# A change to a kernel

A Trainium2 kernel in raw Bass. Each change is traced through the code before it is run; then its result is given, and at the end why.

## The inputs

From the reference program:

~~~python
kernel_name = 'mk_gnn_resnorm_d2_gnn_r8_336cfc'
_drawn_inputs = setup_inputs
def setup_inputs(seed: int=0):
    np.random.seed(seed)
    _w = jnp.asarray
    def _rec_inputs():
        import jax
        import jax.numpy as jnp
        _gk = jax.random.key(seed)
        x = -0.000202 + 1 * jax.random.normal(jax.random.fold_in(_gk, 1), (12500, 64), jnp.float32)
        src = jax.random.randint(jax.random.fold_in(_gk, 2), (400000,), 0, 12500, jnp.int32)
        dst = jnp.minimum((12500 * jax.random.uniform(jax.random.fold_in(_gk, 3), (400000,)) ** 2.0).astype(jnp.int32), 99999)
        _o = jnp.argsort(dst, stable=True)
        src = src[_o]
        dst = dst[_o]
        edge_attr_64 = -2.25437e-05 + 0.999858 * jax.random.normal(jax.random.fold_in(_gk, 12), (400000, 64), jnp.float32)
        edge_type_32 = jax.random.randint(jax.random.fold_in(_gk, 13), (400000,), 0, 32, jnp.int32)
        return (x, src, dst, edge_attr_64, edge_type_32)
    x, src, dst, edge_attr_64, edge_type_32 = _rec_inputs()
    def _L0_gnn_setup():
        import jax, jax.numpy as jnp
        import numpy as np
        NEG_SLOPE = 0.01
        N, E, D, R = (12500, 125000, 64, 32)
        key = jax.random.key(seed)
        ks = jax.random.split(key, 8)
        return {'nfeat': jax.random.normal(ks[0], (N, D), dtype=jnp.float32), 'efeat': jax.random.normal(ks[1], (E, D), dtype=jnp.float32), 'src': jax.random.randint(ks[2], (E,), 0, N, dtype=jnp.int32), 'dst': jax.random.randint(ks[3], (E,), 0, N, dtype=jnp.int32), 'etype': jax.random.randint(ks[4], (E,), 0, R, dtype=jnp.int32), 'relation_weight': jax.random.normal(ks[5], (R, D, D), dtype=jnp.float32) * 0.05, 'res_w1': jax.random.normal(ks[6], (D, D), dtype=jnp.float32) * 0.05, 'res_w2': jax.random.normal(ks[7], (D, D), dtype=jnp.float32) * 0.05}
    _L0_gnn_all = _L0_gnn_setup()
    _L0_gnn_in = {k: v for k, v in _L0_gnn_all.items() if k in ('relation_weight', 'res_w1', 'res_w2')}
    del _L0_gnn_all
    def _L1_gnn_setup():
        import jax, jax.numpy as jnp
        import numpy as np
        key = jax.random.key(seed)
        k1, k2, k3 = jax.random.split(key, 3)
        N_SRC, N_DST, E, D = (12500, 12500, 200000, 64)
        h = jax.random.normal(k1, (N_SRC, D), dtype=jnp.float32)
        src_idx = jax.random.randint(k2, (E,), 0, N_SRC, dtype=jnp.int32)
        dst_idx = jax.random.randint(k3, (E,), 0, N_DST, dtype=jnp.int32)
        return {'h': h, 'src_idx': src_idx, 'dst_idx': dst_idx, 'num_src': N_SRC, 'num_dst': N_DST}
    _L1_gnn_all = _L1_gnn_setup()
    _L1_gnn_in = {k: v for k, v in _L1_gnn_all.items() if k in ()}
    del _L1_gnn_all
    return {'x': x, 'src': src, 'dst': dst, 'edge_attr_64': edge_attr_64, 'edge_type_32': edge_type_32, 'L0_gnn_relation_weight': _L0_gnn_in['relation_weight'], 'L0_gnn_res_w1': _L0_gnn_in['res_w1'], 'L0_gnn_res_w2': _L0_gnn_in['res_w2']}
def setup_inputs(seed=0):
    import zlib
    import numpy as np
    out = dict(_drawn_inputs(seed))
    spreads = {}
    factors = {}
    for name, (base, spread) in spreads.items():
        noise = np.random.default_rng([zlib.crc32(name.encode()), seed]).standard_normal(out[name].shape)
        drawn = base * np.exp(spread * noise) if base else spread * noise
        out[name] = jnp.asarray(drawn.astype(out[name].dtype))
    for name, factor in factors.items():
        out[name] = (out[name] * factor).astype(out[name].dtype)
    return out
~~~

## The kernel

This version passes the check below. Parts that the changes do not touch are left out, as marked.

~~~python
import concourse.bass as bass
from concourse import mybir
from contextlib import ExitStack
F32 = mybir.dt.float32
BF16 = mybir.dt.bfloat16
I32 = mybir.dt.int32
U8 = mybir.dt.uint8
ALU = mybir.AluOpType
ACT = mybir.ActivationFunctionType
AX = mybir.AxisListType
P = 128
N, E, D, R = 12500, 400000, 64, 32
T = E // P
G = 25
CHUNKS = T // G
PAIRS = CHUNKS // 2
NB = -(-N // P)
NPAD = NB * P
TAILROWS = N - (NB - 1) * P
GB = 7
GROUPS = NB // GB
PB = 2 * GB
W = D + 1
RW = D + 2
BIG = 1.0e30
EPS = 1.0e-5
SLOPE = 0.01
PAIR_ROWS = R // 2
# ... lines 29 to 41 stand in the diff
MADE = "made by the program itself, in these bounds"
assert T * P == E and NB * P >= N and G * CHUNKS == T and GB * GROUPS == NB and GROUPS % 2 == 0
assert KEYS == P and BLOCKS * K >= STEPS and FAR % 5 == 0 and FAR % 2 == 1 and PER % 2 == 0
def later(count):
    return not (isinstance(count, int) and count == 0)
def in_rows(v, rows, n):
    flat = v if len(v.shape) == 2 else v.rearrange("p w t -> p (w t)")
    return flat[:, 0:rows * (1 + n)].rearrange("p (w t) -> p w t", t=1 + n)
class Steps:
    def __init__(self, engine, sem):
        self.engine, self.sem, self.base, self.n = engine, sem, 0, 0
    def at(self, base):
        self.base, self.n = base, 0
    def then(self, instruction):
        self.n += 1
        instruction.then_inc(self.sem, 1)
        self.engine.wait_ge(self.sem, self.base + self.n)
def node_gathers(pool, pool_past, link_sem, idx, rows, rows_in, table):
    def gather(g, s):
        pool.wait_ge(link_sem, g + 1)
        pool.sem_inc(pool_past, 1)
        for b in range(GB):
            pool.indirect_dma_start(out=rows[:, s, b, :], out_offset=None, in_=table,
                                    in_offset=bass.IndirectOffsetOnAxis(ap=idx[:, s, b:b + 1], axis=0)).then_inc(rows_in[s], 16)
    with pool.Fori(0, GROUPS // 2) as i:
        gather(2 * i, 0)
        gather(2 * i + 1, 1)
def wide_of(v, n=D):
    return v.unsqueeze(2).to_broadcast([P, v.shape[1], n])
def attention_nodes(nc, sb, ps, sem, res_w1, res_w2, x, xs, ident, iota_row, pool_past, node_end, valid, key, tail,
                    count_s, sums0, ytab):
    with ExitStack() as c:
        DEEP = 4
        landed = sb(c, "landed_n", [P, DEEP, GB, RW])
        rows = sb(c, "rows_n", [P, PB, RW])
        mask = sb(c, "mask_n", [P, GROUPS // 2, PB * P])
        shifted = sb(c, "shifted_n", [P, GROUPS // 2])
        carry = sb(c, "carry_n", [P, PB, RW])
        carry_max = sb(c, "carry_max", [P, PB])
        no_edge = sb(c, "no_edge", [P, NB])
        ex_in = sb(c, "ex_in_n", [P, 2, PB])
        most = sb(c, "most", [P, PB])
        both = sb(c, "both", [P, PB, 2, D])
        bothT = sb(c, "bothT", [P, 2, GB, P])
        part = sb(c, "part", [P, 2, PB, D])
        z = sb(c, "z", [P, PB, D])
        sq = sb(c, "sq", [P, PB, D])
        y = sb(c, "y", [P, 2, PB, D])
        eps = sb(c, "eps", [P, 1])
        spare = sb(c, "spare", [P, 2])
        rstd = sb(c, "rstd", [P, PB])
        w_raw = sb(c, "w_raw", [D, 2, D])
        wT = sb(c, "wT", [P, D])
        BANK = 512
        ps_c = ps(c, "ps_c", [P, 2, BANK])
        ps_t = [ps(c, f"ps_t{k}", [P, 4, P]) for k in range(2)]
        ps_o = [ps(c, f"ps_o{k}", [P, 2, BANK]) for k in range(2)]
        ps_w = ps_c[:, 0, 0:D]
        ex = ps_t[1][:, 3, 0:2 * PB].rearrange("p (k b) -> p k b", k=2)
        den = ps_t[1][:, 3, 2 * PB:3 * PB]
        stat = ps_o[1][:, 1, GB * D:GB * D + 4 * PB].rearrange("p (k b) -> p k b", k=4)
        def by_group(v, n):
            return v.rearrange("p (s b) d -> p s b d", s=n)
        def wide_by_group(v, n, width):
            return v.rearrange("p (s b) -> p s b", s=n).unsqueeze(3).to_broadcast([P, n, GB, width])
        def in_banks(v, n, width):
            return v[:, 0:n, 0:GB * width].rearrange("p s (b d) -> p s b d", d=width)
# ... lines 109 to 456 left out
def gnn_program(nc, x, src, dst, edge_attr, etype, rel_w, res_w1, res_w2, out):
    ctx = ExitStack()
    with ctx:
# ... lines 460 to 471 left out
        step_keys = nc.dram_tensor("step_keys", (UC * P, MT), U8).ap()
        cum_list = nc.dram_tensor("cum_list", (16 + UC * P,), I32).ap()
# ... lines 474 to 516 left out
        with ExitStack() as c1:
# ... lines 518 to 521 left out
            C0 = FAR * G
# ... lines 523 to 560 left out
            hot_high = sb(c1, "hot_high", [P, TPP, UC], BF16)
            ps_m = ps(c1, "ps_m", [P, 3, UC])
            marks = sb(c1, "marks", [P, UC])
            all_m = sb(c1, "all_m", [P, UC])
            cum = sb(c1, "cum", [P, UC])
            cum_i = sb(c1, "cum_i", [P, UC], I32)
            u_no = sb(c1, "u_no", [P, UC])
            base = sb(c1, "base", [P, UC])
            kk = sb(c1, "kk", [P, UC, MT])
            kk8 = sb(c1, "kk8", [P, UC, MT], U8)
# ... lines 571 to 595 left out
            with nc.Block() as block:
# ... lines 597 to 612 left out
                        for k in range(4):
                            sp.wait_ge(taken[k], b + 1)
                        sp.dma_start(table_by_part[:, bass.ds(b, 1), :],
                                     rows[:, s:s + 1, :, :].rearrange("p o r c -> p o (r c)")).then_inc(stored[s], 16)
                    opening(sp, store, False)
                    sp.dma_start(src_sb[:, 0:T], src_v).then_inc(idx_in, 16)
                    with nc.allow_non_contiguous_dma(reason="one number of each partition"):
                        sp.dma_start(head_next[0:P - 1, :], dst[T:E].rearrange("(p t) -> p t", p=P - 1)[:, 0:1]).then_inc(idx_in, 16)
                    sp.wait_ge(blank_ready, 1)
                    sp.dma_start(table[NPAD * PAIR_ROWS:, :].rearrange("a c -> (a c)").rearrange("(p f) -> p f", p=P),
                                 blank[:, :]).then_inc(cum_out, 16)
                    sp.dma_start(cum_list[0:16].unsqueeze(0), blank[0:1, 0:16].bitcast(I32)).then_inc(cum_out, 16)
                    part(sp, store, 1, 6)
                    sp.wait_ge(keys_ready, 1)
                    sp.dma_start(tile_keys.rearrange("(p k) e -> p (k e)", p=P), key_f[:, :]).then_inc(keys_out, 16)
                    part(sp, store, 6, 12)
                    sp.wait_ge(cum_ready, 1)
                    with nc.allow_non_contiguous_dma(reason="a list by step from one by partition"):
                        sp.dma_start(cum_list[16:].rearrange("(c p) -> p c", p=P), cum_i[:, :]).then_inc(cum_out, 16)
                    part(sp, store, 12, 14)
                    sp.wait_ge(cum_out, 48)
                    for v, at in enumerate((16, 17, 1)):
                        sp.dma_start(cum_at[:, v, :, :],
                                     cum_list[at:at + BLOCKS * K].rearrange("(p b j) -> p b j", b=LB, j=K)).then_inc(cum_in, 16)
                    part(sp, store, 14, 18)
                    sp.wait_ge(lists_ready, 1)
                    sp.dma_start(pe_list.rearrange("(p f) -> p f", p=LP), pe_rows[:, :, :].rearrange("p b j -> p (b j)")).then_inc(lists_out, 16)
                    sp.dma_start(sp_list.rearrange("(p f) -> p f", p=LP), sp_rows[:, :, :].rearrange("p b j -> p (b j)")).then_inc(lists_out, 16)
                    part(sp, store, 18, 20)
                    sp.wait_ge(lists_out, 32)
                    sp.dma_start(pe_tab[:, :], pe_list.unsqueeze(0)).then_inc(lists_in, 16)
                    sp.dma_start(sp_tab[:, :], sp_list.unsqueeze(0)).then_inc(lists_in, 16)
                    part(sp, store, 20, END)
                    closing(store)
                    sp.wait_ge(kk_ready, 1)
                    sp.dma_start(step_keys.rearrange("(c p) e -> p c e", p=P), kk8[:, :, :]).then_inc(kk_out, 16)
                    for s in range(SLOTS):
                        sp.wait_ge(stored[s], 16 * len(range(s, NB, SLOTS)))
                    sp.wait_ge(idx_in, 64)
                    sp.wait_ge(lists_in, 32)
                    sp.wait_ge(kk_out, 16)
                @block.gpsimd
                def _(pool):
                    pool.iota(iota_row[:, :], [[1, PB * P]], base=0, channel_multiplier=0,
                              allow_small_or_imprecise_dtypes=True).then_inc(iota_done, 1)
                    pool.iota(iota_col[:, :], [[0, 1]], base=0, channel_multiplier=1,
                              allow_small_or_imprecise_dtypes=True).then_inc(iota_done, 1)
                    def duplicate(b, s, i):
                        if later(b):
                            pool.wait_ge(xbT_ready, b)
                        pool.sem_inc(pool_past, 1)
                        pool.tensor_copy(xb[:, :, :], xs[:, bass.ds(b, 1), :].to_broadcast([P, 2, D])).then_inc(xb_ready, 1)
                        if later(i):
                            pool.wait_ge(stored[s], 16 * i)
                        pool.sem_inc(pool_past, 1)
                        pool.tensor_copy(rows[:, s, PAIR_ROWS - POOL_DUP:PAIR_ROWS, D:2 * D],
                                         xs[:, bass.ds(b, 1), :].to_broadcast([P, POOL_DUP, D])).then_inc(dup_ready, 1)
                    opening(pool, duplicate)
                    pool.iota(tile_no[:, :], [[1, TPP]], base=1, channel_multiplier=TPP,
                              allow_small_or_imprecise_dtypes=True).then_inc(iota_done, 1)
                    pool.iota(u_no[:, :], [[P, UC]], base=-1, channel_multiplier=1,
                              allow_small_or_imprecise_dtypes=True).then_inc(iota_done, 1)
                    pool.iota(block_no[:, :], [[K, LB]], base=0, channel_multiplier=K * LB,
                              allow_small_or_imprecise_dtypes=True).then_inc(iota_done, 1)
                    part(pool, duplicate, 1, 12)
                    pool.wait_ge(cum_ready, 1)
# ... lines 679 to 685 stand in the diff
                        part(pool, duplicate, n, n + 1)
                    part(pool, duplicate, 20, END)
                    closing(duplicate)
                    pool.wait_ge(idx_in, 64)
                    pool.sem_inc(pool_past, 1)
                    pool.indirect_dma_start(
                        out=sample[:, :], out_offset=None, in_=x,
                        in_offset=bass.IndirectOffsetOnAxis(ap=src_sb[:, 0:1], axis=0)).then_inc(sampled, 16)
                    pool.wait_ge(sampled, 16)
                @block.tensor
                def _(pe):
                    pe.wait_ge(const_done, 1)
                    def transpose_x(b, k):
                        pe.wait_ge(xb_ready, b + 1)
                        pe.sem_inc(pe_past, 1)
                        nc.tensor.transpose(ps_x[k][:, :], xb[:, :, :].rearrange("p a d -> p (a d)"), ident[:, :]).then_inc(xT_ready, 1)
                    def project(b, s, i):
                        if not (isinstance(b, int) and b == NB - 1):
                            transpose_x(b + 1, (s + 1) % 2)
                        pe.wait_ge(xbT_ready, b + 1)
                        if not later(b):
                            pe.wait_ge(w_in, 64)
                        for k in range(4):
                            if later(b):
                                pe.wait_ge(taken[k], b)
                            u, h = k // 2, k % 2
                            nc.tensor.matmul(ps_p[k][:, :], xbT[64 * h:64 * h + D, s, :],
                                             w_all[64 * h:64 * h + D, u, :, :].rearrange("d c e -> d (c e)"),
                                             start=True, stop=True).then_inc(proj_ready[k], 1)
                    transpose_x(0, 0)
                    opening(pe, project, False)
                    part(pe, project, 1, 7)
                    pe.wait_ge(hots_ready, 1)
                    for k in range(TPP):
                        last = nc.tensor.matmul(ps_m[:, 0, :], hot_low[:, k, :], hot_high[:, k, :], start=k == 0, stop=k == TPP - 1)
                    last.then_inc(marks_mm, 1)
                    part(pe, project, 7, 9)
                    pe.wait_ge(marks_ready, 1)
                    nc.tensor.matmul(ps_m[:, 1, :], upto[:, :], marks[:, :], start=True, stop=True)
                    nc.tensor.matmul(ps_m[:, 2, :], ones[:, :], marks[:, :], start=True, stop=True).then_inc(cum_mm, 1)
                    part(pe, project, 9, END)
                    closing(project)
                def take_out(engine, copy, k, b, s, i):
                    engine.wait_ge(proj_ready[k], b + 1)
                    if later(i):
                        engine.wait_ge(stored[s], 16 * i)
                    copy(rows[:, s, 4 * k:4 * k + 4, :].rearrange("p q (v e) -> p q v e", e=D)[:, :, 0:VECS:2, :],
                         ps_p[k][:, :].rearrange("p (q v e) -> p q v e", q=4, v=2)).then_inc(taken[k], 1)
                @block.vector
                def _(dve):
                    link = Steps(dve, prep)
                    nc.vector.memset(xs[96:P, LAST:, :], 0.0).then_inc(x_zero, 1)
                    nc.vector.memset(src_sb[:, T:], 0).then_inc(idx_pad, 1)
                    nc.vector.memset(dst_sb[:, 0:1], -1).then_inc(idx_pad, 1)
                    nc.vector.memset(dst_sb[:, 1 + T:], 0).then_inc(idx_pad, 1)
                    nc.vector.memset(head_next[:, :], -1).then_inc(idx_pad, 1)
                    nc.vector.memset(type_sb[:, T:], 0).then_inc(idx_pad, 1)
                    dve.wait_ge(iota_done, 2)
                    nc.vector.tensor_scalar(ident[:, :], iota_row[:, 0:P], iota_col[:, 0:1], None, ALU.is_equal).then_inc(const_done, 1)
                    def quarters(b, s, i):
                        take_out(dve, nc.vector.tensor_copy, 0, b, s, i)
                        nc.vector.tensor_copy(rows[:, s, 0:DVE_DUP, D:2 * D],
                                              xs[:, bass.ds(b, 1), :].to_broadcast([P, DVE_DUP, D]))
                        take_out(dve, nc.vector.tensor_copy, 2, b, s, i)
                    opening(dve, quarters)
                    nc.vector.memset(blank[:, :], 0.0).then_inc(blank_ready, 1)
# ... lines 752 to 773 left out
                    nc.vector.tensor_tensor(hot_high[:, :, :], iota_row[:, 0:UC].unsqueeze(1).to_broadcast([P, TPP, UC]),
                                            u_high[:, :].unsqueeze(2).to_broadcast([P, TPP, UC]), ALU.is_equal).then_inc(hots_ready, 1)
# ... lines 776 to 781 left out
                    link.then(nc.vector.tensor_tensor_scan(cum[:, :], ones[:, 0:UC], all_m[:, :], 0.0, ALU.mult, ALU.add))
# ... lines 783 to 796 left out
                    dve.wait_ge(kk_in, 16 * UC)
                    link.then(nc.vector.tensor_tensor(kk[:, :, :], kk[:, :, :], base[:, :].unsqueeze(2).to_broadcast([P, UC, MT]), ALU.subtract))
# ... lines 799 to 823 left out
        with ExitStack() as c2:
# ... lines 825 to 858 left out
            after = sb(c2, "after", [P, P])
# ... lines 860 to 863 left out
            before = sb(c2, "before", [P, NB])
# ... lines 865 to 898 left out
            with nc.Block() as block:
                @block.sync
                def _(sp):
# ... lines 902 to 924 left out
                    def far(c, s):
                        for j in range(PER):
                            inputs(PER * c + j, j % 2)
                            if j >= 2 or later(c):
                                outputs(PER * c + j - 2, j % 2)
# ... lines 930 to 939 left out
                    far(0, 0)
                    with sp.Fori(0, (FAR - 1) // 2) as i:
                        far(2 * i + 1, 1)
                        far(2 * i + 2, 0)
# ... lines 944 to 946 left out
                    def near(n, m):
                        c, s = FAR + 10 * n + m, (m + 1) % 2
                        if not isinstance(c, int) or c >= FAR + 2:
# ... lines 950 to 955 left out
                    with sp.Fori(1, (CHUNKS - FAR) // 10) as n:
# ... lines 957 to 959 left out
                def _(pool):
# ... lines 961 to 971 left out
                    with pool.Fori(0, FAR // 2) as i:
                        gather(2 * i, 0, True)
                        gather(2 * i + 1, 1, True)
                    gather(FAR - 1, 0, True)
                    gather(FAR, 1, False)
                    with pool.Fori(FAR // 2 + 1, PAIRS) as i:
# ... lines 978 to 981 left out
                def _(dve):
# ... lines 983 to 986 left out
                    nc.vector.tensor_copy(counting[:, :, :], iota_row[:, 0:LO_RUN].unsqueeze(2).to_broadcast([P, LO_RUN, 2 * G]))
                    nc.vector.tensor_scalar(off_lo[:, :], iota_row[:, 0:LO_PARTS], float(LO_RUN), None, ALU.mult)
                    link_far.then(nc.vector.tensor_scalar(off_hi[:, :], iota_row[:, 0:HI_PARTS], float(HI_RUN), None, ALU.mult))
                    link_far.then(nc.vector.tensor_scalar(lane[:, :], iota_col[:, 0:1], 1.0, None, ALU.add))
                    link_far.then(nc.vector.memset(mx[:, G:G + 1], -BIG))
                    link_far.then(nc.vector.memset(run[:, :, G], 0.0))
                    link_far.then(nc.vector.memset(keep.rearrange("p (w t) -> p w t", t=1 + G)[:, :, 0], 0.0))
                    def hots(c, link):
                        if later(c):
                            dve.wait_ge(onehot_ready, c)
                        at = bass.ds(c * G, G)
                        at_d = bass.ds(c * G + 1, G)
                        nc.vector.tensor_scalar(digit[:, 0, :, 0], src_sb[:, at], P - 1, None, ALU.bitwise_and)
                        nc.vector.tensor_scalar(digit[:, 1, :, 0], src_sb[:, at], 7, None, ALU.logical_shift_right)
                        nc.vector.tensor_scalar(digit[:, 0, :, 1], dst_sb[:, at_d], P - 1, None, ALU.bitwise_and)
                        link.then(nc.vector.tensor_scalar(digit[:, 1, :, 1], dst_sb[:, at_d], 7, None, ALU.logical_shift_right))
                        for k, rest, off, parts in ((0, rest_lo, off_lo, LO_PARTS), (1, rest_hi, off_hi, HI_PARTS)):
                            last = nc.vector.tensor_tensor(
                                rest[:, :, :], digit[:, k, :, :].rearrange("p g e -> p (g e)").unsqueeze(1).to_broadcast([P, parts, 2 * G]),
                                off[:, :].unsqueeze(2).to_broadcast([P, parts, 2 * G]), ALU.subtract)
                        link.then(last)
                        if later(c):
                            dve.wait_ge(onehot_used, c)
                        for hot, rest, run_of, parts in ((lo, rest_lo, LO_RUN, LO_PARTS), (hi, rest_hi, HI_RUN, HI_PARTS)):
                            last = nc.vector.tensor_tensor(
                                hot.rearrange("p (a b) e -> p a b e", b=run_of),
                                counting[:, 0:run_of, :].unsqueeze(1).to_broadcast([P, parts, run_of, 2 * G]),
                                rest[:, :, :].unsqueeze(2).to_broadcast([P, parts, run_of, 2 * G]),
                                ALU.is_equal)
                        last.then_inc(onehot_ready, 1)
                    hots(0, link_far)
                    assert link_far.n == SETUP
                    def picks(c, j):
                        b, k = PER * c + j, j % 2
                        dve.wait_ge(key_in[k], 16 * (PER // 2 * c + j // 2 + 1))
                        if j >= 2 or later(c):
                            dve.wait_ge(found_mm, b - 1)
                        nc.vector.tensor_scalar(pick[:, k, :], keyb[:, k, :], lane[:, 0:1], None,
                                                ALU.is_equal).then_inc(pick_ready, 1)
                    def front(c, link, far=False):
                        if far:
                            picks(c, 0)
                        if not (isinstance(c, int) and c == CHUNKS - 1):
                            hots(c + 1, link)
                        if far:
                            picks(c, 1)
                        at = bass.ds(c * G, G)
                        at_d = bass.ds(c * G + 1, G)
                        link.then(nc.vector.tensor_tensor(same[:, :], dst_sb[:, at_d], dst_sb[:, at], ALU.is_equal))
                        link.then(nc.vector.tensor_scalar(gap[:, :], same[:, :], -1.0, BIG, ALU.add, ALU.mult))
                    def back(c, s, i, link, far=False, t0=0, t1=G, before=G):
                        n, k = t1 - t0, c + (1 if t0 else 0)
                        arg_t, att_t = gd[:, s, t0:t1, :], att[:, t0:t1]
                        add_t, run_t = in_rows(add, W, n), in_rows(run, W, n)
                        dve.wait_ge(ef_in[s], 16 * (i + 1))
                        if far:
                            dve.wait_ge(gd_in[s], 16 * G * (i + 1))
                        else:
                            dve.wait_ge(pd_in[s], 16 * (i - (FAR // 2 - s)))
                        nc.vector.tensor_tensor(arg_t, arg_t, ef[:, s, t0:t1, :], ALU.add).then_inc(tanh_arg, 1)
                        if far:
                            picks(c, 2)
                        if t0:
                            dve.wait_ge(gs_rest, 16 * n)
                        else:
                            dve.wait_ge(gs_in[s], 16 * (G * i + t1))
                        dve.wait_ge(tanh_done, k + 1)
# ... lines 1054 to 1065 stand in the diff
                            nc.vector.tensor_copy(mx[:, 0:1], mx[:, G:G + 1])
                        link.then(nc.vector.tensor_copy(side[:, t0:t1], odd[:, s, t0:t1]))
                        link.then(nc.vector.tensor_tensor_scan(mx[:, 1 + t0:1 + t1], gap[:, t0:t1], att_t, mx[:, t0:t0 + 1], ALU.add, ALU.max))
                        link.then(nc.vector.tensor_tensor(ex_in[:, 0, t0:t1], att_t, mx[:, 1 + t0:1 + t1], ALU.subtract))
                        link.then(nc.vector.tensor_tensor(ex_in[:, 1, t0:t1], mx[:, t0:t1], gap[:, t0:t1], ALU.add))
                        nc.vector.tensor_tensor(ex_in[:, 1, t0:t1], ex_in[:, 1, t0:t1], mx[:, 1 + t0:1 + t1], ALU.subtract).then_inc(exp_arg, 1)
# ... lines 1072 to 1078 stand in the diff
                            add_t[:, 0:D, 1:].rearrange("p d t -> p t d"), gs[:, s, t0:t1, D:2 * D],
                            weight[:, t0:t1].unsqueeze(2).to_broadcast([P, n, D]), ALU.mult))
                        for w0, w1 in ((0, WH), (WH, W)):
                            last = nc.vector.tensor_tensor_scan(run_t[:, w0:w1, :].rearrange("p w t -> p (w t)"),
                                                                keep[:, 0:(w1 - w0) * (1 + n)],
                                                                add_t[:, w0:w1, :].rearrange("p w t -> p (w t)"),
# ... lines 1085 to 1091 stand in the diff
                        link_far.at(SETUP + c * FAR_STEPS)
                        front(c, link_far, True)
                        back(c, s, i, link_far, True)
                        assert link_far.n == FAR_STEPS, link_far.n
                    def near_chunk(c, s, i):
                        link_near.at((c - FAR) * NEAR_STEPS)
                        front(c, link_near)
                        back(c, s, i, link_near)
                        assert link_near.n == NEAR_STEPS, link_near.n
                    def counts():
                        dve.wait_ge(hist_done, 1)
                        nc.vector.tensor_copy(count_s[:, :], hist[:, 0:NB])
                        plan.then(nc.vector.tensor_copy(count_d[:, :], hist[:, NB:2 * NB]))
                        nc.vector.tensor_scalar(valid[:, :], count_d[:, :], 1.0, None, ALU.min).then_inc(counted, 1)
                        nc.vector.tensor_scalar(after[:, :], iota_row[:, 0:P], iota_col[:, 0:1], None, ALU.is_gt)
                        nc.vector.tensor_tensor(goes_on[:, :], dst_sb[:, T:T + 1], head_next[:, :], ALU.is_equal)
                        plan.then(nc.vector.tensor_scalar(small[:, 0:1], dst_sb[:, T:T + 1], 5.0, None, ALU.add))
                        plan.then(nc.vector.tensor_tensor(small[:, 1:2], small[:, 0:1], goes_on[:, :], ALU.mult))
                        plan.then(nc.vector.tensor_scalar(key[:, :], small[:, 1:2], -5.0, None, ALU.add))
                        nc.vector.tensor_copy(wide[:, 0, :], key[:, 0:1].to_broadcast([P, P]))
                        dve.wait_ge(count_mm, 1)
                        plan.then(nc.vector.tensor_copy(total[:, :], ps_all))
                        plan.then(nc.vector.tensor_tensor_scan(before[:, :], ones[:, 0:NB], total[:, :], 0.0, ALU.mult, ALU.add))
                        plan.then(nc.vector.tensor_tensor(before[:, :], before[:, :], total[:, :], ALU.subtract))
                        plan.then(nc.vector.tensor_tensor(before[:, :], before[:, :], ps_in, ALU.add))
                        nc.vector.tensor_scalar(node_end[:, :], before[:, :], -1.0, 0.0, ALU.add, ALU.max)
                        nc.vector.tensor_scalar(count_d[:, :], count_d[:, :], 1.0, None, ALU.max)
                        plan.then(nc.vector.tensor_scalar(count_s[:, :], count_s[:, :], 1.0, None, ALU.max))
                        nc.vector.reciprocal(count_d[:, :], count_d[:, :])
                        plan.then(nc.vector.reciprocal(count_s[:, :], count_s[:, :]))
                    def tails():
                        dve.wait_ge(run_ready, CHUNKS + 1)
                        nc.vector.tensor_copy(tail[:, 0:W], in_rows(run, W, G - EARLY)[:, :, G - EARLY])
                        plan.then(nc.vector.tensor_copy(tail[:, W:RW], mx[:, G:G + 1]))
                        nc.vector.tensor_copy(wide[:, 1, :], tail[:, W:RW].to_broadcast([P, P])).then_inc(tail_ready, 1)
                        dve.wait_ge(tail_mm, 1)
                        plan.then(nc.vector.tensor_scalar(group[:, :], ps_wide[:, 0, :], key[:, 0:1], None, ALU.is_equal))
                        plan.then(nc.vector.tensor_scalar(work[:, :], group[:, :], -1.0, BIG, ALU.add, ALU.mult))
                        plan.then(nc.vector.tensor_tensor(work[:, :], work[:, :], ps_wide[:, 1, :], ALU.add))
                        plan.then(nc.vector.tensor_reduce(small[:, 2:3], work[:, :], AX.X, ALU.max))
                        nc.vector.tensor_tensor(small[:, 3:4], tail[:, W:RW], small[:, 2:3], ALU.subtract).then_inc(ex_arg, 1)
                        plan.then(nc.vector.tensor_tensor(work[:, :], group[:, :], after[:, :], ALU.mult))
                        plan.then(nc.vector.tensor_reduce(small[:, 0:1], work[:, :], AX.X, ALU.max))
                        plan.then(nc.vector.tensor_scalar(small[:, 0:1], small[:, 0:1], -1.0, 1.0, ALU.mult, ALU.add))
                        plan.then(nc.vector.tensor_tensor(tail[:, W:RW], small[:, 2:3], small[:, 0:1], ALU.mult))
                        dve.wait_ge(ex_done, 1)
                        nc.vector.tensor_scalar(tail[:, 0:W], tail[:, 0:W], small[:, 1:2], None, ALU.mult)
                    far_chunk(0, 0, 0)
                    far_chunk(1, 1, 0)
                    with dve.Fori(1, FAR // 2) as i:
                        far_chunk(2 * i, 0, i)
                        far_chunk(2 * i + 1, 1, i)
                    far_chunk(FAR - 1, 0, FAR // 2)
                    near_chunk(FAR, 1, FAR // 2)
                    with dve.Fori(FAR // 2 + 1, PAIRS - 1) as i:
                        near_chunk(2 * i, 0, i)
                        near_chunk(2 * i + 1, 1, i)
                    near_chunk(CHUNKS - 3, 0, PAIRS - 1)
                    link_near.at((CHUNKS - 2 - FAR) * NEAR_STEPS)
                    front(CHUNKS - 2, link_near)
                    counts()
                    back(CHUNKS - 2, 1, PAIRS - 1, link_near)
                    front(CHUNKS - 1, link_near)
                    for t0, t1 in LAST:
                        back(CHUNKS - 1, 0, PAIRS, link_near, False, t0, t1, before=t0 or G)
                    tails()
                @block.scalar
                def _(act):
                    def take_found(b, k):
                        act.wait_ge(found_mm, b + 1)
                        if later(b) and later(b - 1):
                            act.wait_ge(found_out, 16 * (b - 1))
                        nc.scalar.copy(found[:, k, :], acc[k]).then_inc(found_ready, 1)
                    def chunk(c, s, i, far=False, t0=0, t1=G):
                        n, k = t1 - t0, c + (1 if t0 else 0)
                        arg_t, run_t, keep_t = gd[:, s, t0:t1, :], in_rows(run, W, n), in_rows(keep, WH, n)
                        if far:
                            if later(c):
                                take_found(PER * c - 1, 1)
                            take_found(PER * c, 0)
                        act.wait_ge(tanh_arg, k + 1)
                        nc.scalar.activation(arg_t, arg_t, ACT.Tanh).then_inc(tanh_done, 1)
                        if far:
                            take_found(PER * c + 1, 1)
                        act.wait_ge(exp_arg, k + 1)
                        nc.scalar.activation(weight[:, t0:t1], ex_in[:, 0, t0:t1], ACT.Exp)
                        nc.scalar.activation(decay[:, t0:t1], ex_in[:, 1, t0:t1], ACT.Exp).then_inc(decay_done, 1)
                        act.wait_ge(decay_done, k + 1)
                        if n < G:
                            nc.scalar.copy(keep_t[:, :, 0], zero[:, 0:WH])
                        nc.scalar.copy(keep_t[:, :, 1:],
# ... lines 1183 to 1188 stand in the diff
                        nc.scalar.copy(rowbuf[:, s, t0:t1, 0:W], run_t[:, :, 1:].rearrange("p w t -> p t w"))
                        nc.scalar.copy(rowbuf[:, s, t0:t1, W], mx[:, 1 + t0:1 + t1]).then_inc(rows_ready, 1)
# ... lines 1191 to 1198 stand in the diff
                        chunk(2 * i, 0, i, True)
                        chunk(2 * i + 1, 1, i, True)
                    chunk(FAR - 1, 0, FAR // 2, True)
                    take_found(BLOCKS - 1, 1)
                    chunk(FAR, 1, FAR // 2)
                    with act.Fori(FAR // 2 + 1, PAIRS) as i:
                        chunk(2 * i, 0, i)
                        chunk(2 * i + 1, 1, i)
                    for t0, t1 in LAST:
                        chunk(CHUNKS - 1, 0, PAIRS, False, t0, t1)
                    act.wait_ge(ex_arg, 1)
                    nc.scalar.activation(small[:, 1:2], small[:, 3:4], ACT.Exp).then_inc(ex_done, 1)
                    act.wait_ge(stored[0], 16 * (PAIRS + 2))
                    act.wait_ge(stored[1], 16 * PAIRS)
                @block.tensor
                def _(pe):
                    pe.wait_ge(init_done, 1)
                    nc.tensor.matmul(hist, zero[:, 0:P], zero[:, 0:2 * NB], start=True, stop=False)
                    def histogram(c):
                        pe.wait_ge(onehot_ready, c + 1)
                        for g in range(G):
                            for e in range(2):
                                last = nc.tensor.matmul(hist[:, e * NB:(e + 1) * NB], lo[:, :, 2 * g + e], hi[:, :, 2 * g + e],
                                                        start=False, stop=False)
                        last.then_inc(onehot_used, 1)
                    def walk(c, j):
                        b, k = PER * c + j, j % 2
                        _, slots = nc.values_load_multi_w_load_instructions(
                            pe_tab[0:1, bass.ds(16 * b, 16)], engines=[mybir.EngineType.PE], min_val=0, max_val=K,
                            skip_runtime_bounds_check_because=MADE)
                        if j >= 2 or later(c):
                            pe.wait_ge(found_ready, b - 1)
                        for h in range(2):
                            nc.tensor.matmul(acc[k][:, h * BANK:(h + 1) * BANK], zero[:, 0:P], zero[:, :], start=True, stop=False)
                        pe.wait_ge(win_in[k], 32 * (PER // 2 * c + j // 2 + 1))
                        pe.wait_ge(pick_ready, b + 1)
                        for t in range(K):
                            at_w = nc.s_assert_within(slots[0] - slots[t] + t, 0, K - 1, skip_runtime_bounds_check_because=MADE) if t else 0
                            nc.tensor.matmul(acc[k][0:MT, bass.ds(slots[t] * D, D)], pick[:, k, t * MT:(t + 1) * MT],
                                             win[:, k, bass.ds(at_w, 1), :].rearrange("p o d -> p (o d)"), start=False, stop=False)
                        nc.tensor.matmul(acc[k][:, BANK:BANK + D], zero[:, 0:P], zero[:, 0:D], start=False, stop=True)
                        if j or later(c):
                            pe.wait_ge(found_ready, b)
                        nc.tensor.matmul(acc[k][:, 0:D], ident[:, :], found[:, 1 - k, bass.ds(slots[K] * D, D)],
                                         start=False, stop=True).then_inc(found_mm, 1)
                    histogram(0)
                    for j in range(PER):
                        walk(0, j)
                    with pe.Fori(1, FAR) as c:
                        histogram(c)
                        for j in range(PER):
                            walk(c, j)
                    with pe.Fori(FAR, CHUNKS) as c:
                        histogram(c)
                    nc.tensor.matmul(hist, zero[:, 0:P], zero[:, 0:2 * NB], start=False, stop=True).then_inc(hist_done, 1)
                    pe.wait_ge(counted, 1)
                    nc.tensor.matmul(ps_in, upto[:, :], count_d[:, :], start=True, stop=True)
                    nc.tensor.matmul(ps_all, ones[:, :], count_d[:, :], start=True, stop=True).then_inc(count_mm, 1)
                    pe.wait_ge(tail_ready, 1)
                    nc.tensor.matmul(ps_wide[:, 0, :], wide[:, 0, :], ident[:, :], start=True, stop=True)
                    nc.tensor.matmul(ps_wide[:, 1, :], wide[:, 1, :], ident[:, :], start=True, stop=True).then_inc(tail_mm, 1)
        xs = sb(ctx, "xs", [P, NB, D])
        attention_nodes(nc, sb, ps, sem, res_w1, res_w2, x, xs, ident, iota_row, pool_past, node_end, valid, key, tail,
                        count_s, sums0, ytab)
        with ExitStack() as c4:
            idx = sb(c4, "idx", [P, 2, G], I32)
            gy = sb(c4, "gy", [P, 2, G, D])
# ... lines 1266 to 1380 left out
~~~

## The check

Each version is built for the chip and then run in the instruction-level simulator with its race detector on. The run must end, and the outputs must be finite and agree with the reference within bounds. A version can fail by a data race, a semaphore race, a deadlock, NaN or inf, wrong values, a read of memory that it has not written, or a refusal by the build. The simulator fills memory that was never written with NaN and refuses most reads of bytes that still belong to an earlier tile.

## Change 1, to the kernel above

~~~diff
--- before.py
+++ after.py
@@ -29,13 +29,13 @@
 VECS = 3
 KEYS = 4 * R
 MT = 5 * G
-FAR = 55
+FAR = 45
 TPP = (CHUNKS - FAR) // 5
 TILES = P * TPP
 WINDOWS = NPAD // 4
 STEPS = TILES - 1 + N // 4
 K = 15
-PER = 6
+PER = 8
 BLOCKS = PER * FAR
 UC = -(-(BLOCKS * K + 1) // P)
 SPARE_W = K
@@ -679,7 +679,7 @@
                     pool.wait_ge(keys_out, 16)
                     pool.sem_inc(pool_past, 1)
                     for n in range(12, 20):
-                        for u in range((n - 12) * 5, min((n - 11) * 5, UC)):
+                        for u in range((n - 12) * 6, min((n - 11) * 6, UC)):
                             pool.indirect_dma_start(
                                 out=kk[:, u, :], out_offset=None, in_=tile_keys,
                                 in_offset=bass.IndirectOffsetOnAxis(ap=cum_i[:, u:u + 1], axis=0)).then_inc(kk_in, 16)
@@ -1054,12 +1054,14 @@
                         vec = gs[:, s, t0:t1, :].rearrange("p g (c d) -> p g c d", c=2)
                         nc.vector.tensor_tensor(prod[:, t0:t1, :], arg_t, vec[:, :, 0, :], ALU.mult)
                         link.then(nc.vector.tensor_tensor(arg_t, arg_t, vec[:, :, 1, :], ALU.mult))
+                        if far:
+                            picks(c, 3)
                         if later(k):
                             dve.wait_ge(rows_ready, k)
                         nc.vector.tensor_reduce(att_of[:, 0, t0:t1], prod[:, t0:t1, :], AX.X, ALU.add)
                         link.then(nc.vector.tensor_reduce(att_of[:, 1, t0:t1], arg_t, AX.X, ALU.add))
                         if far:
-                            picks(c, 3)
+                            picks(c, 4)
                         nc.vector.tensor_copy(add_t[:, :, 0], in_rows(run, W, before)[:, :, before])
                         link.then(nc.vector.copy_predicated(att_t, odd[:, s, t0:t1], att_of[:, 1, t0:t1]))
                         if not t0:
@@ -1072,7 +1074,7 @@
                         link.then(nc.vector.copy_predicated(gs[:, s, t0:t1, D:2 * D],
                                                             side[:, t0:t1].unsqueeze(2).to_broadcast([P, n, D]), gs[:, s, t0:t1, 0:D]))
                         if far:
-                            picks(c, 4)
+                            picks(c, 5)
                         dve.wait_ge(keep_ready, k + 1)
                         nc.vector.tensor_copy(add_t[:, D, 1:], weight[:, t0:t1])
                         link.then(nc.vector.tensor_tensor(
@@ -1085,7 +1087,8 @@
                                                                 0.0, ALU.mult, ALU.add)
                         last.then_inc(run_ready, 1)
                         if far:
-                            picks(c, 5)
+                            picks(c, 6)
+                            picks(c, 7)
                         if not (isinstance(c, int) and c == CHUNKS - 1):
                             edge_rows(link, c + 2, s, far)
                     def far_chunk(c, s, i):
@@ -1183,6 +1186,7 @@
                                        decay[:, t0:t1].unsqueeze(1).to_broadcast([P, WH, n])).then_inc(keep_ready, 1)
                         if far:
                             take_found(PER * c + 2, 0)
+                            take_found(PER * c + 3, 1)
                         act.wait_ge(run_ready, k + 1)
                         if later(i):
                             act.wait_ge(stored[s], 16 * i)
@@ -1191,8 +1195,9 @@
                         act.wait_ge(rows_ready, k + 1)
                         act.dma_start(sums0_v[:, bass.ds(c * G + t0, n), :], rowbuf[:, s, t0:t1, :]).then_inc(stored[s], 16)
                         if far:
-                            take_found(PER * c + 3, 1)
                             take_found(PER * c + 4, 0)
+                            take_found(PER * c + 5, 1)
+                            take_found(PER * c + 6, 0)
                     chunk(0, 0, 0, True)
                     chunk(1, 1, 0, True)
                     with act.Fori(1, FAR // 2) as i:
~~~

### Trace

1. The hunks, in order.
- Constants: FAR 55→45, PER 6→8. These resize TPP, TILES, STEPS, BLOCKS and UC, and the loop bounds on every queue.
- Pool `kk` gathers: 6 per part instead of 5, touching `kk`, `cum_i`, `kk_in`.
- DVE `back`: `picks(c, 3)` moves ahead of the `rows_ready` wait, 4 takes its place and 5 takes 4's. 6 and 7 follow `run_ready`. Touches `pick`, `keyb`, `key_in`, `found_mm`, `pick_ready`.
- ACT: take_found 3 moves before the `run_ready` wait; 4, 5, 6 follow the store. Touches `found`, `acc`, `found_ready`, `found_out`.

2. Constants. TPP = 80//5 = 16, TILES = 2048, STEPS = 2047+3125 = 5172, BLOCKS = 360. BLOCKS*K = 5400 ≥ 5172. FAR = 45 is odd and divisible by 5, and PER is even. Every visible assert term touched by the change holds.

3. UC = ceil(5401/128) = 43. Do the gathers cover it? Parts 12 to 19 give 8*6 = 48 places, clipped by `min(..., UC)` to columns 0..42. DVE waits `16 * UC` = 688, exactly 43 gathers. The old factor 5 would stop at 40, so this edit is required.

4. DRAM lists. `cum_list` has 16+5504 = 5520 entries, and the furthest read ends at 17+5400 = 5417. The largest step, 5171, has high part 40 < 43. `ps_m` takes 3*43*4 = 516 bytes, within one bank. The split `b=LB` needs LB to divide 360; LB's definition is left out. The list tables grow with BLOCKS, about 1920 bytes each if they hold 16 I32 per block. `kk` grows 2000 bytes and `kk8` 500. The total cannot be formed.

5. Loop bounds. DVE far chunks are 0, 1, then i=1..21 for 2..43, then 44; near starts at 45 in slot 1. Its `pd_in` wait is 16*(22-(22-1)) = 16; chunk 46, slot 0, i=23 waits 16*(23-22) = 16. Pool gathers 0..43, 44, 45, then pairs 23..61. SP near has 80//10 = 8 groups and parity (m+1)%2 matches 45+10n+m. All agree.

6. Index coverage. DVE picks run 0,1,2,3,4,5,6,7 per chunk. ACT takes 8c-1, 8c, 8c+1, 8c+2, 8c+3, 8c+4, 8c+5, 8c+6, with slots 1,0,1,0,1,0,1,0. The last chunk ends at 8*44+6 = 358 and `take_found(BLOCKS - 1, 1)` takes 359, odd. PE walks 360 blocks. `key_in` at c=1, j=0 waits 16*5, the fifth load of slot 0. None is skipped or doubled.

7. Can DVE and ACT wait on each other? `picks(b)` needs `found_mm >= b-1`, so walk b-2, which waits `found_ready >= b-2`, meaning take b-3.
- picks 3 needs take 8c, before Tanh, and DVE has already passed `tanh_done`.
- picks 4 needs take 8c+1, which follows Tanh and asks only for pick 1.
- picks 5 needs take 8c+2, after `keep_ready`; `exp_arg` has been raised.
- picks 6 needs take 8c+3, ahead of ACT's `run_ready` wait, and pick 3 is issued before `exp_arg`.
- picks 7 needs take 8c+4, after the row copies; `run_ready` was raised before picks 6.

8. Across the chunk boundary: picks 8c needs take 8c-3, the previous chunk's 5. Then `hots(c + 1)` waits `onehot_used >= c+1`, so PE must finish walk 8c-1, which needs take 8c-2: the previous chunk's 6, placed at its end. Pick 8c-1 was issued. picks 2 needs take 8c-1, at the start of ACT's chunk c. The graph closes for c=1, 22 and 44 alike.

9. Take 8c+3 also waits `found_out >= 16*(8c+2)`, so block 8c+1 is stored. SP issues that after inputs 8c+3, which walk 8c+3 needs anyway. The bodies of `inputs` and `outputs` are left out.

10. Races: pick slot k is rewritten only once walk b-2 has incremented `found_mm`. Take b overwrites found[k], which walk b-1 reads; its wait `found_mm >= b+1` covers that read. acc[k] is rewritten by walk b+2 after `found_ready >= b+1`. `picks` never calls `link.then`, so FAR_STEPS still holds. The moved pick shares no bytes with the reduces.

11. Weighing: no printed line fails. The riskiest placement is picks 6 and 7 after `run_ready`, closed by take 3 before ACT's `run_ready` wait and takes 4 to 6 after the store. What remains is unseen: table space, LB's split and SP's hidden waits. The forecast is a pass.

Verdict before the run: it passes the check (chance of passing: 77 in 100).

### Result

The version passed the check. It also gave the right result on a Trainium2 chip.

## Why change 1 passed

A near version deadlocked:

~~~text
DeadlockException: Deadlock detected!
simulate(): machine quiescent with 23 timeline(s) still parked — deadlock:
  The program has branches, so an instruction said to be still to come may never run.
  Core 0: DVE is stuck at I-1745 (TensorTensor, kernel.py:798): kk_in (Sem139) is 640 and must be >= 688. Everything found on this core that adds to it has run; PL I-902 (DMACopy, kernel.py:683) is the last in program order.
  Core 0: SP is stuck at I-404 (EventSemaphore, just before kernel.py:615): taken0 (Sem117) is 92 and must be >= 93. DVE I-1755 (TensorCopy, kernel.py:732) would add 1, but comes 5 instructions after I-1745, where DVE is stuck; 5 more instructions would add to it.
[cut]
~~~

From that version to this one:

~~~diff
--- before.py
+++ after.py
@@ -680,5 +680,5 @@
                     pool.sem_inc(pool_past, 1)
                     for n in range(12, 20):
-                        for u in range((n - 12) * 5, min((n - 11) * 5, UC)):
+                        for u in range((n - 12) * 6, min((n - 11) * 6, UC)):
                             pool.indirect_dma_start(
                                 out=kk[:, u, :], out_offset=None, in_=tile_keys,
~~~

The change could most easily have broken at the count of `kk` gathers. With `FAR = 45` and `PER = 8`, `BLOCKS` is 360 and `UC` is ceil(5401/128) = 43. DVE waits with `dve.wait_ge(kk_in, 16 * UC)`, which is 688. Pool issues the gathers in eight parts. `range((n - 12) * 6, min((n - 11) * 6, UC))` reaches columns 0 to 42, the last part issuing only column 42, so 43 gathers of 16 give exactly 688.

The near version differs only in the factor 5. Its eight parts stop at column 39, so 40 gathers give 640. The message says the same: `kk_in` is 640, must be >= 688, and the last Pool gather in program order has run. SP's wait on `taken0` (92 against 93) is a consequence, since the DVE copy that would add to it comes after the stuck instruction. Under the old constants `UC` was ceil(4951/128) = 39, so the 40 places of factor 5 were enough.

The deciding rule comes from the code, and the message confirms it: the gathers issued must reach the number the wait counts. The Trainium skill's DMA page adds that a DMA raises its semaphore by 16 in full. A hang of the near version on a chip is likely, not run.

The trace in hindsight. The forecast was right. Step 3 decided it: it computed 43 gathers and 688, and stated that factor 5 "would stop at 40", which the near version's 640 confirms. Step 4 left the `LB` split and the table space open, and steps 9 and 11 left SP's hidden waits open. Those rested on left-out lines. The build and the completed run settle that the tensors fit, that the split is accepted and that the hidden waits do not block in the simulator; the correct chip result agrees.

To carry over. When a change to constants enlarges a count that a wait is computed from, recount the producer loop whose trips are a hard-coded factor times a fixed number of parts. Its clipped total must still reach the awaited count.
